# Four window-attention transformer layers with normalisation and MLP over images

A Trainium2 kernel in raw Bass, and a series of changes to it. Each change is traced through the code, then its result is given.

The kernel handles 16 images in four groups; a group has 128 pairs of windows, taken as 32 quads of four pairs, and passes through four layers of window attention and MLP. Each compute engine runs its own program, in which `quad_steps` unrolls the first and last iterations and loops over the rest, while `on(d)` lets one iteration work on several neighbouring quads at different stages. `pe` does the matmuls and transposes into the eight banks of `ps`; `act` applies activations and copies; `dve` adds bias, takes maxima, divides, adds residuals and gathers statistics; `pool` subtracts, finishes the statistics and normalizes the attention input from layer 1 on. Many SBUF buffers have two slots chosen by parity. Semaphores alone order the engines: a `Unit` turns a quad or pair into the count that its stage must have reached.

## The inputs

The reference program's inputs, by name, type and shape:

~~~text
x: float32 [16, 56, 56, 96]
L0_conv_mask_matrix: float32 [1024, 1, 49, 49]
L0_conv_norm1_scale: float32 [96]
L0_conv_norm1_bias: float32 [96]
L0_conv_qkv_w: float32 [96, 288]
L0_conv_qkv_b: float32 [288]
L0_conv_rel_bias_table: float32 [169, 12]
L0_conv_proj_w: float32 [96, 96]
L0_conv_proj_b: float32 [96]
L0_conv_norm2_scale: float32 [96]
L0_conv_norm2_bias: float32 [96]
L0_conv_mlp_w1: float32 [96, 384]
L0_conv_mlp_b1: float32 [384]
L0_conv_mlp_w2: float32 [384, 96]
L0_conv_mlp_b2: float32 [96]
L1_conv_norm1_w: float32 [96]
L1_conv_norm1_b: float32 [96]
L1_conv_qkv_w: float32 [96, 288]
L1_conv_qkv_b: float32 [288]
L1_conv_rel_bias_table: float32 [169, 12]
L1_conv_proj_w: float32 [96, 96]
L1_conv_proj_b: float32 [96]
L1_conv_norm2_w: float32 [96]
L1_conv_norm2_b: float32 [96]
L1_conv_mlp_w1: float32 [96, 384]
L1_conv_mlp_b1: float32 [384]
L1_conv_mlp_w2: float32 [384, 96]
L1_conv_mlp_b2: float32 [96]
L2_conv_norm1_w: float32 [96]
L2_conv_norm1_b: float32 [96]
L2_conv_qkv_w: float32 [288, 96]
L2_conv_qkv_b: float32 [288]
L2_conv_rel_bias_table: float32 [169, 12]
L2_conv_proj_w: float32 [96, 96]
L2_conv_proj_b: float32 [96]
L2_conv_norm2_w: float32 [96]
L2_conv_norm2_b: float32 [96]
L2_conv_fc1_w: float32 [384, 96]
L2_conv_fc1_b: float32 [384]
L2_conv_fc2_w: float32 [96, 384]
L2_conv_fc2_b: float32 [96]
L3_conv_ln1_g: float32 [96]
L3_conv_ln1_b: float32 [96]
L3_conv_qkv_w: float32 [96, 288]
L3_conv_qkv_b: float32 [288]
L3_conv_proj_w: float32 [96, 96]
L3_conv_proj_b: float32 [96]
L3_conv_rpb_table: float32 [169, 4]
L3_conv_ln2_g: float32 [96]
L3_conv_ln2_b: float32 [96]
L3_conv_fc1_w: float32 [96, 384]
L3_conv_fc1_b: float32 [384]
L3_conv_ln3_g: float32 [384]
L3_conv_ln3_b: float32 [384]
L3_conv_fc2_w: float32 [384, 96]
L3_conv_fc2_b: float32 [96]
~~~

## The kernel

This version passes the check below. Parts that the changes do not touch are left out, as marked.

~~~python
import numpy as np
import concourse.bass as bass
from concourse import mybir
from contextlib import ExitStack
F32 = mybir.dt.float32
ALU = mybir.AluOpType
ACT = mybir.ActivationFunctionType
AX = mybir.AxisListType
B, H, W, C = 16, 56, 56, 96
WS, SHIFT = 7, 3
N = WS * WS
NWR = H // WS
PAIRS_IMG = NWR * NWR // 2
ROW2 = 64
TOK = ROW2 + WS * WS
PAIR = 2 * N
IMGS = 4
GROUPS = B // IMGS
NP = IMGS * PAIRS_IMG
QUAD = 4
NQ = NP // QUAD
HID = 4 * C
HC = HID // 128
LAYERS = 4
EPS = 1e-5
HEADS = [12, 12, 12, 4]
KEYROW = 4 * N
TABLE = 2 * WS - 1
P = 128
# ... lines 30 to 45 left out
    def __init__(self, index, count, offset=0, pairs=0, pair_count=None):
        self.base, self.count, self.offset = index, count, offset
        self.pairs, self.pair_count = pairs, pair_count
        self.static = isinstance(index, int)
    def __add__(self, d):
        return Unit(self.base, self.count, self.offset + d, self.pairs, self.pair_count)
    def __sub__(self, d):
        return self + -d
    def pair(self, d):
        return Unit(self.pairs, self.pair_count, self.offset * QUAD + d)
    @property
    def index(self):
        return self.base + self.offset
    @property
    def done(self):
        return self.count + self.offset + 1
# ... lines 62 to 84 left out
def build(nc, d, x_in, out):
    ctx = ExitStack()
    with ctx:
        def sb(name, shape):
            return ctx.enter_context(nc.sbuf_tensor(name, shape, F32))
        def sem(name):
            return ctx.enter_context(nc.semaphore(name))
# ... lines 92 to 118 left out
        QT = sb("QT", [C, 2, QUAD, PAIR])
        room = sb("room", [P, 2 * QUAD * 2 * KEYROW])
        S = sb("S", [TOK, 2, 12 * N])
        mx = sb("mx", [TOK, 2, 12])
        PT = sb("PT", [PAIR, 2, 6, 2, N])
# ... lines 124 to 126 left out
        OT = sb("OT", [C + 1, QUAD, PAIR])
# ... lines 128 to 130 left out
        G = sb("G", [P, 2, HC, QUAD * PAIR])
# ... lines 132 to 139 left out
        ps = ctx.enter_context(nc.psum_tensor("ps", [P, 8, 512], F32))
# ... lines 141 to 180 left out
        O_BANK, Z_BANK, X_BANK = 5, 6, 7
# ... lines 182 to 186 left out
        LAYER_WAITS = LAYERS * NP
        LAYER_QUADS = LAYERS * NQ
        RSTD_PHASES = 2 * LAYERS - 2
        def quad_steps(eng, base, body, full=4):
            skew, unroll = 2, 2
            pbase = base * QUAD if isinstance(base, int) else eng.snap(base * QUAD)
            for i in range(-skew, full):
                body(Unit(0, base, i, 0, pbase), i, lambda d: 0 <= i + d < NQ)
            with eng.Fori(full, NQ - skew - unroll + 1, unroll) as r:
                n = eng.snap(base + r)
                r4 = eng.snap(r * QUAD)
                n4 = eng.snap(pbase + r4)
                nc.disable_value_cache = False
                for j in range(unroll):
                    body(Unit(r, n, j, r4, n4), j, lambda d: True)
                nc.disable_value_cache = True
            for i in range(NQ - skew, NQ + skew + 1):
                body(Unit(0, base, i, 0, pbase), i, lambda d: 0 <= i + d < NQ)
        def outputs_of(nh):
            width = 2 * (C // nh) + 2
            return ps[0:TOK, O_BANK, 0:QUAD * width * nh // 2].rearrange("p (j b n) -> p j b n", j=QUAD, n=width)
        def stand(eng):
            eng.sem_inc(s_stand, 1)
        def waits(eng):
            def wait(s, p):
                if not (p.static and p.index < 0):
                    eng.wait_ge(s, p.done)
            return wait
        def runs():
            A = NWR
# ... lines 217 to 245 left out
        def mask_quad(sp, g, q, slot):
            for w in range(2):
                src = bass.AP(d["L0_conv_mask_matrix"].tensor,
                              (g * NP + q * QUAD) * (2 * N * N) + w * N * N,
                              [[N, N], [2 * N * N, QUAD], [1, N]])
                sp.dma_start(mask0[ROW2 * w:ROW2 * w + N, slot, :, :], src).then_inc(s_mask[slot], 16)
        def mask_stream(sp, g):
            with sp.Fori(2, NQ, 2) as q:
                for j in range(2):
                    sp.wait_ge(a_mb, g * NP + q * QUAD + (j - 1) * QUAD)
                    mask_quad(sp, g, q + j, j)
        TOK_DMAS = len(list(runs()))
        LOADS = TOK_DMAS
        n_const = [0]
        def stage(l):
            return room[:, 12 * N * l:12 * N * l + HEADS[l] * N]
        def load_bias(eng, l, loaded):
            nh = HEADS[l]
            for r in range(WS):
                staged = stage(l)[WS * r:WS * (r + 1), :].rearrange("p (h a b) -> p h a b", h=nh, a=WS)
                for rk in range(WS):
                    src = bass.AP(d[names(l)["table"]].tensor, (r + rk) * TABLE,
                                  [[1, WS], [TABLE * TABLE, nh], [1, WS]])
                    eng.dma_start(staged[:, :, rk, :], src).then_inc(loaded, 16)
        @block.sync
        def _(sp):
            def load(dst, src):
                sp.dma_start(dst, src).then_inc(s_const, 16)
                n_const[0] += 16
# ... lines 275 to 282 left out
                def row(name):
                    return d[k[name]].rearrange("(a n) -> a n", a=1)
                def col(name):
                    return d[k[name]].rearrange("(n a) -> n a", a=1)
# ... lines 287 to 324 left out
        def _(pool):
# ... lines 326 to 338 left out
            for l in range(LAYERS):
                pool.dma_start(stage(l)[ROW2:ROW2 + N, :], stage(l)[0:N, :]).then_inc(s_bsec, 16)
            with pool.Fori(0, GROUPS) as g:
                xb = pool.snap((g % 2) * NP, min_val=0, max_val=NP)
                for l in range(LAYERS):
                    base = pool.snap(g * LAYER_QUADS + l * NQ)
                    mbase = base
                    def norm(k):
                        if l == 0:
                            pool.wait_ge(s_nm, g * 2 + k + 1)
                            pool.tensor_tensor(rstd[:, 0:IMGS], vpe[:, 0:IMGS], neghalf[:, 0:IMGS],
                                               ALU.pow).then_inc(s_pow, 1)
                    def token_rstd(first, phase):
                        count = (g * RSTD_PHASES + phase) * NQ
                        count = count + first.index // QUAD if first.static else pool.snap(count + first.index // QUAD)
                        four = bass.ds(first.index, QUAD)
                        pool.tensor_tensor(rstd[:, four], mv[:, four, 1], eps[:, :], ALU.add).then_inc(s_ve, 1)
                        pool.wait_ge(s_ve, count + 1)
                        stand(pool)
                        pool.tensor_tensor(rstd[:, four], rstd[:, four], neghalf[:, :], ALU.pow).then_inc(s_rstd, 1)
                    norm(0)
                    wait = waits(pool)
                    n = HEADS[l] * N
                    def masked(quad, j, s):
                        if s == 0:
                            loaded = (g * NQ + quad.index - j % 2 + 2) * 16
                            pool.wait_ge(s_mask[j % 2], loaded if quad.static else pool.snap(loaded))
                        masks_of = mask0[:, j % 2, s, :].unsqueeze(1).to_broadcast([TOK, 12, N])
                        pool.tensor_tensor(masked_bias[:, s % 2, :, :],
                                           bias[0][0:TOK, 0, :].rearrange("p (h k) -> p h k", k=N), masks_of,
                                           ALU.add).then_inc(a_mb, 1)
                    def attend(i, j, on):
                        for s in range(QUAD):
                            if l == 0 and s < 3 and on(0):
                                masked(i, j, s + 1)
                            if l == 0 and s == 3 and on(1):
                                masked(i + 1, j + 1, 0)
                            if on(0):
                                wait(a_mx, i.pair(s))
                                v = S[:, s % 2, 0:n].rearrange("p (h k) -> p h k", k=N)
                                m = mx[:, s % 2, 0:HEADS[l]].unsqueeze(2).to_broadcast([TOK, HEADS[l], N])
                                pool.tensor_tensor(v, v, m, ALU.subtract).then_inc(a_sub, 1)
                            if s == 0 and on(-3):
                                done = i - 3
                                wait(a_agg, done)
                                stand(pool)
                                pool.tensor_copy(mv[:, bass.ds(done.index * QUAD, QUAD), :],
                                                 agg[:, (j + 1) % 2, :, :]).then_inc(a_mv, 1)
                                if l > 0:
                                    wait(a_mv, done)
                                    token_rstd(Unit(done.index * QUAD, None), 2 * l - 1)
                            if s == 1 and l > 0 and on(2):
                                ahead = i + 2
                                four = bass.ds(ahead.index * QUAD, QUAD)
                                known = (g * RSTD_PHASES + 2 * l - 2) * NQ + ahead.index + 1
                                pool.wait_ge(s_rstd, known if i.static else pool.snap(known))
                                if on(1):
                                    wait(a_t1, i + 1)
                                pool.tensor_tensor(xn[:, :, :], x[:, bass.ds(xb + ahead.index * QUAD, QUAD), :],
                                                   mv[:, four, 0:1].to_broadcast([PAIR, QUAD, C]),
                                                   ALU.subtract).then_inc(a_xc, 1)
                            if s == 2 and l > 0 and on(2):
                                wait(a_xc, i + 2)
                                pool.tensor_tensor(xn[:, :, :], xn[:, :, :],
                                                   rstd[:, bass.ds((i + 2).index * QUAD, QUAD)].unsqueeze(2)
                                                   .to_broadcast([PAIR, QUAD, C]), ALU.mult).then_inc(a_xn, 1)
                    if l == 0:
                        pool.sem_inc(a_xc, NQ)
                    quad_steps(pool, base, attend, 4)
                    norm(1)
                    mwait = waits(pool)
                    def mlp(i, j0, on):
                        s = j0 % 2
                        if on(1):
                            p = i + 1
                            mwait(m_xn, p)
                            v = x[:, bass.ds(xb + p.index * QUAD, QUAD), :]
                            b = c2[0:PAIR, l, :].unsqueeze(1).to_broadcast([PAIR, QUAD, C])
                            pool.tensor_tensor(v, v, b, ALU.add).then_inc(m_c2, 1)
                        if l < LAYERS - 1 and on(-2):
                            mwait(m_mv, i - 2)
                            token_rstd(Unit((i - 2).index * QUAD, None), 2 * l)
                        if l == LAYERS - 1 and on(0):
                            pool.wait_ge(l_vp, g * NQ + i.index + 1)
                            pool.tensor_tensor(r3[:, s, :], vp3[:, s, :], neghalf[:, 0:QUAD],
                                               ALU.pow).then_inc(l_pow, 1)
                    quad_steps(pool, mbase, mlp)
        @block.scalar
        def _(act):
            act.wait_ge(s_memset, 2)
            load_bias(act, 0, s_braw0)
            act.wait_ge(s_const, n_const[0])
            with act.Fori(0, GROUPS) as g:
                xb = act.snap((g % 2) * NP, min_val=0, max_val=NP)
                for l in range(LAYERS):
                    base = act.snap(g * LAYER_QUADS + l * NQ)
                    mbase = base
                    wait = waits(act)
                    nh = HEADS[l]
                    blocks = nh // 2
                    def attend(i, j, on):
                        o = (j + 1) % 2
                        kind = 0 if nh == 12 else 1
                        def key_slot(a):
                            return act.activation(
                                Kbd[:, o, :, :, a, :].rearrange("p j w n -> p (j w) n"),
                                Kps.rearrange("p (g n) -> p g n", n=N), ACT.Copy, scale=kmask[:, kind, a:a + 1])
                        for s in range(QUAD):
                            if l == 0 and s == 0 and on(2):
                                ahead = i + 2
                                act.wait_ge(s_nmr, g + 1)
                                if not i.static:
                                    stand(act)
                                if on(1):
                                    wait(a_t1, i + 1)
                                at = bass.ds(ahead.index * QUAD, 1)
                                act.activation(xn[:, :, :], x[:, bass.ds(xb + ahead.index * QUAD, QUAD), :],
                                               ACT.Identity, bias=nmr[:, at], scale=vpe[:, at]).then_inc(a_xn, 1)
                            e = (s + 1) % 2
                            prior = i.pair(s - 1)
# ... lines 459 to 475 left out
                            if s == 3 and on(2):
                                wait(a_t1, i + 2)
                                act.activation(hT[0:C, :, :, :, :].rearrange("p j w a n -> p (j w) a n"),
                                               XTps.rearrange("p (g n) -> p g n", n=N).unsqueeze(2)
                                               .to_broadcast([C, 2 * QUAD, 2, N]), ACT.Identity, bias=gb[:, l, 1:2],
                                               scale=gb[:, l, 0:1]).then_inc(a_ht, 1)
                            if has_prior:
# ... lines 483 to 485 left out
                                act.activation(
                                    PT[:, e, 0:blocks, :, :].rearrange("p (b t) w n -> p b (t w) n", b=banks),
                                    PTps[:, 0:banks, 0:2 * k, 0:N], ACT.Copy).then_inc(a_pte, 1)
                            if s == 1 and on(1):
                                key_slot(1)
# ... lines 491 to 495 left out
                    def mlp(i, j0, on):
                        s = j0 % 2
                        if on(1):
                            p, t = i + 1, (s + 1) % 2
                            mwait(m_t, p)
                            mwait(m_w1, p - 2)
                            act.activation(h4[0:C, t, :, :].rearrange("p a b -> p (a b)"),
                                           ps[0:C, t, 0:QUAD * PAIR], ACT.Identity,
                                           bias=gb[:, l, 3:4], scale=gb[:, l, 2:3]).then_inc(m_h, 1)
                        if on(0):
                            mwait(m_w1, i)
                            mwait(m_w2, i - 2)
                            func = ACT.Gelu_apprx_tanh if l == 0 else ACT.Gelu
                            act.activation(G[:, s, :, :], ps[:, 2:2 + HC, 0:QUAD * PAIR], func).then_inc(m_g, 1)
                    def mlp3(i, j0, on):
                        s = j0 % 2
# ... lines 512 to 535 left out
        def _(pe):
            pe.wait_ge(s_const, n_const[0])
            with pe.Fori(0, GROUPS) as g:
                for l in range(LAYERS):
                    base = pe.snap(g * LAYER_QUADS + l * NQ)
                    mbase = base
                    wait = waits(pe)
                    nh = HEADS[l]
                    blocks = nh // 2
                    Ops = outputs_of(nh)
                    def busy(bank, times):
                        for _ in range(times):
                            pe.matmul(ps[:, bank, :], ident[:, :], w2[:, :, :, :].rearrange("p l c n -> p (l c n)")[:, 0:512], start=True, stop=True)
                    def norm0(k):
                        for n in range(2):
                            busy(0, 4)
                            pe.wait_ge(s_avg, g * 8 + 4 * k + 2 * n + 1)
                            pe.matmul(ps[0:PAIR, X_BANK, 0:IMGS], average[:, :], isum[:, :],
                                      start=True, stop=True).then_inc(s_avg, 1)
                    if l == 0:
                        norm0(0)
                    def attend(i, j, on):
                        t, o = j % 2, (j + 1) % 2
                        def project(dst, col, at):
                            return pe.matmul(dst.rearrange("p (g n) -> p g n", n=N), wqkv[:, l, col:col + C], at,
                                             start=True, stop=True)
                        def values(first):
                            for jj in range(2):
                                for w in range(2):
                                    twice = hT[:, first + jj, w, :, :].rearrange("p a n -> p (a n)")
                                    at = (2 * jj + w) * C
                                    last = pe.matmul(Vps[:, at:at + C], twice, wqkv[:, l, 2 * C:3 * C],
                                                     start=True, stop=True)
                            return last
                        tokens_of = hT[:, :, :, 0, :].rearrange("p j w n -> p (j w) n")
                        for s in range(QUAD):
# ... lines 572 to 590 left out
                            if on(-1) if s < 2 else on(0):
                                wait(a_pte, before)
                                p = (s + 2) % 4
                                if s == 2:
                                    wait(a_o, i - 1)
                                    wait(a_v0e, i)
                                if s == 0:
                                    wait(a_v2e, i - 1)
                                room_of = Vbd if nh == 12 else Vbd3
                                for b in range(blocks):
                                    for w in range(2):
                                        last = pe.matmul(Ops[ROW2 * w:ROW2 * w + N, p, b, :], PT[:, s % 2, b, w, :],
                                                         room_of[:, o if s < 2 else t, p, w, b, :],
                                                         start=True, stop=True)
                                if s == 1:
                                    last.then_inc(a_pv, 1)
                            if s == 0 and on(-2):
                                wait(a_ote, i - 2)
                                for p in range(QUAD):
                                    last = pe.matmul(Yps[:, C * p:C * (p + 1)], OT[:, p, :], wp[:, l, :],
                                                     start=True, stop=True)
                                last.then_inc(a_y, 1)
                            if s == 0 and on(1):
                                wait(a_ht, i + 1)
                                values(0).then_inc(a_v0, 1)
                            if s == 1 and on(1):
                                wait(a_res, i - 2)
                                project(Kps, C, tokens_of).then_inc(a_k, 1)
                                wait(a_v0e, i + 1)
                                project(XTps, 0, tokens_of).then_inc(a_q, 1)
                            if s == 2 and on(1):
                                wait(a_qe, i + 1)
                                values(2).then_inc(a_v2, 1)
                            if s == 3 and on(-1):
                                wait(a_o, i - 1)
                                if on(1):
                                    wait(a_ke, i + 1)
                                for p in range(QUAD):
                                    last = pe.transpose(OTps[:, P * p:P * p + TOK], Ot[:, p, :], ident[0:TOK, 0:TOK])
                                last.then_inc(a_ot, 1)
                            if s == 3 and on(2):
                                wait(a_xn, i + 2)
                                if on(1):
                                    wait(a_v2e, i + 1)
                                for p in range(QUAD):
                                    last = pe.transpose(XTps[:, PAIR * p:PAIR * (p + 1)], xn[:, p, :],
                                                        ident[0:PAIR, 0:PAIR])
                                last.then_inc(a_t1, 1)
                            if on(-1) if s == 0 else on(0):
                                wait(a_pte, before)
                                pe.transpose(ps[:, 3, 0:P], ident[:, :], ident[:, :])
                                wait(a_exp, prior)
                                for b in range(blocks):
                                    at = PTps[:, b // 3, 2 * (b % 3):2 * (b % 3) + 2, :]
                                    last = pe.transpose(at.rearrange("p w q -> p (w q)")[:, 0:TOK],
                                                        S[:, e, PAIR * b:PAIR * (b + 1)], ident[0:TOK, 0:TOK])
                                last.then_inc(a_pt, 1)
                    quad_steps(pe, base, attend, 4)
                    if l == 0:
                        norm0(1)
                    mwait = waits(pe)
                    lbase = g * NQ
                    def second(p, t):
                        mwait(m_g, p)
                        mwait(m_res, p - 2)
                        for j in range(QUAD):
                            for c in range(HC):
                                last = pe.matmul(ps[0:PAIR, 6 + t, C * j:C * (j + 1)],
                                                 G[:, t, c, PAIR * j:PAIR * (j + 1)], w2[:, l, c, :],
                                                 start=(c == 0), stop=(c == HC - 1))
                        last.then_inc(m_w2, 1)
                    def first(p, t, bank):
                        mwait(m_xn, p)
                        for j in range(QUAD):
                            last = pe.transpose(ps[0:C, bank, PAIR * j:PAIR * (j + 1)], xn4[:, t, j, :], ident[0:PAIR, 0:PAIR])
                        last.then_inc(m_t, 1)
                    def mlp(i, j0, on):
                        s = j0 % 2
                        o = (s + 1) % 2
                        if i.static and i.index < 0:
                            busy(5, 3)
                        if on(1):
                            mwait(m_h, i - 1)
                            first(i + 1, o, o)
                        if on(0):
                            mwait(m_h, i)
                            mwait(m_g, i - 1)
                            for c in range(HC):
                                last = pe.matmul(
                                    ps[:, 2 + c, 0:QUAD * PAIR], w1[:, l, P * c:P * (c + 1)],
                                    h4[:, s, :, :].rearrange("p a q -> p (a q)"),
                                    start=True, stop=True)
                            last.then_inc(m_w1, 1)
                        if on(-1):
                            second(i - 1, o)
                    def mlp3(i, j0, on):
                        s = j0 % 2
                        o = (s + 1) % 2
                        if on(1):
                            p = i + 1
                            mwait(m_h, p)
                            for j in range(QUAD):
                                k = (lbase + p.index) * QUAD + j
                                if not (p.static and p.index * QUAD + j < 2):
                                    pe.wait_ge(l_g, k - 1)
                                last = pe.matmul(ps[0:PAIR, 1 + j % 2, 0:HID], h4[:, o, j, :], w1[:, l, :],
                                                 start=True, stop=True).then_inc(l_w1, 1)
                            pe.wait_ge(l_w1, (lbase + p.index + 1) * QUAD)
                            pe.sem_inc(m_w1, 1)
                        if on(0):
                            pe.wait_ge(l_n, lbase + i.index + 1)
                            mwait(m_g, i - 1)
                            for j in range(QUAD):
                                for c in range(HC):
                                    last = pe.transpose(ps[:, 3 + c, PAIR * j:PAIR * (j + 1)],
                                                        gl[:, s, j, P * c:P * (c + 1)], ident[0:PAIR, 0:PAIR])
                            last.then_inc(l_t, 1)
                        if on(2):
                            mwait(m_h, i + 1)
                            first(i + 2, s, 0)
                        if on(-1):
                            second(i - 1, o)
                    quad_steps(pe, mbase, mlp3 if l == LAYERS - 1 else mlp)
        @block.vector
        def _(dve):
# ... lines 716 to 734 left out
            dve.wait_ge(s_tab, LAYERS)
            def stats(u, half, at, n, t, bn):
                stand(dve)
                for j in range(n):
                    last = dve.bn_stats(bst[:, t, j, :], x[:, half + (at + j), :])
                last.then_inc(bn, 1)
            def aggregate(u, n, t, bn, ag):
                dve.wait_ge(bn, u.done)
                stand(dve)
                for j in range(n):
                    last = dve.bn_aggr(agg[:, t, j, :], bst[:, t, j, :])
                last.then_inc(ag, 1)
            def keep(u, at, n, t, ag, kept):
                dve.wait_ge(ag, u.done)
                dve.tensor_copy(mv[:, bass.ds(at, n), :], agg[:, t, 0:n, :]).then_inc(kept, 1)
            def all_stats(u, half, at, n, t, bn, ag, kept):
                stats(u, half, at, n, t, bn)
                aggregate(u, n, t, bn, ag)
                keep(u, at, n, t, ag, kept)
            dve.wait_ge(s_x, 16 * LOADS)
            def load_stats(i, j, on):
                if on(0):
                    stats(i, 0, i.index * QUAD, QUAD, j % 2, x_bn)
                if on(-1):
                    aggregate(i - 1, QUAD, (j + 1) % 2, x_bn, x_agg)
                    keep(i - 1, (i - 1).index * QUAD, QUAD, (j + 1) % 2, x_agg, x_mv)
            quad_steps(dve, 0, load_stats, 2)
            with dve.Fori(0, GROUPS) as g:
                xb = dve.snap((g % 2) * NP, min_val=0, max_val=NP)
                next_xb = dve.snap(((g + 1) % 2) * NP, min_val=0, max_val=NP)
                for l in range(LAYERS):
# ... lines 766 to 773 left out
                    def norm(k):
                        if l > 0:
                            if k:
                                dve.wait_ge(s_rstd, (g * RSTD_PHASES + 2 * l) * NQ)
                                stand(dve)
                            return
                        if k:
                            dve.wait_ge(a_mv, base + NQ)
                        else:
                            dve.wait_ge(x_mv, (g + 1) * NQ)
                        done = g * 2 + k
                        chain = g * 8 + 4 * k
                        means = mv[:, :, 0].rearrange("p (i a) -> p i a", i=IMGS)
                        dev = vpe[:, :].rearrange("p (i a) -> p i a", i=IMGS)
                        imb = imean[:, :].unsqueeze(2).to_broadcast([PAIR, IMGS, PAIRS_IMG])
                        ch = g * 12 + 6 * k
                        dve.reduce_sum(isum[:, :], means, axis=AX.X).then_inc(s_avg, 1)
                        dve.wait_ge(s_avg, chain + 2)
                        dve.tensor_copy(imean[:, :], ps[0:PAIR, X_BANK, 0:IMGS]).then_inc(s_chain, 1)
                        dve.wait_ge(s_chain, ch + 1)
                        dve.tensor_tensor(dev, means, imb, ALU.subtract).then_inc(s_chain, 1)
                        dve.wait_ge(s_chain, ch + 2)
                        dve.tensor_tensor(vpe[:, :], vpe[:, :], vpe[:, :], ALU.mult).then_inc(s_chain, 1)
                        dve.wait_ge(s_chain, ch + 3)
                        dve.tensor_tensor(vpe[:, :], vpe[:, :], mv[:, :, 1], ALU.add).then_inc(s_chain, 1)
                        dve.wait_ge(s_chain, ch + 4)
                        dve.reduce_sum(isum[:, :], dev, axis=AX.X).then_inc(s_avg, 1)
                        dve.wait_ge(s_avg, chain + 4)
                        dve.tensor_scalar(vpe[:, 0:IMGS], ps[0:PAIR, X_BANK, 0:IMGS], EPS, None, ALU.add).then_inc(s_nm, 1)
                        dve.tensor_copy(means, imb).then_inc(s_chain, 1)
                        dve.wait_ge(s_pow, done + 1)
                        dve.tensor_copy(dev, rstd[:, 0:IMGS].unsqueeze(2).to_broadcast([PAIR, IMGS, PAIRS_IMG])
                                        ).then_inc(s_chain, 1)
                        dve.wait_ge(s_chain, ch + 6)
                        if k == 0:
                            dve.scalar_tensor_tensor(nmr[:, :], mv[:, :, 0], -1.0, vpe[:, :], ALU.mult,
                                                     ALU.mult).then_inc(s_nmr, 1)
                        stand(dve)
                    scale = vpe if l == 0 else rstd
                    def normed(dst, p):
                        return dve.tensor_scalar(dst, x[:, xb + p, :], mv[:, p, 0:1], scale[:, bass.ds(p, 1)],
                                                 ALU.subtract, ALU.mult)
                    norm(0)
                    Ops = outputs_of(nh)
                    if l in (0, 3):
                        ones = Vbd if nh == 12 else Vbd3
                        dve.tensor_copy(ones[:, :, :, :, :, 2 * dh:2 * dh + 2].rearrange("p s j w t n -> p (s j w t) n"),
                                        vones[:, :].unsqueeze(1).to_broadcast([PAIR, 16 * blocks, 2]))
                    dve.memset(ps[:, O_BANK, :], 1.0).then_inc(s_ones, 1)
                    dve.wait_ge(s_ones, g * LAYERS + l + 1)
                    vb, vm = (Vbd, vmask[:, 0:16]) if nh == 12 else (Vbd3, vmask[:, 16:64])
                    def attend(i, j, on):
                        t, o = j % 2, (j + 1) % 2
                        def values(first):
                            return dve.tensor_tensor(
                                vb[:, o, first:first + 2, :, :, 0:2 * dh].rearrange("p j w t n -> p (j w t) n"),
                                Vps.rearrange("p (t n) -> p t n", n=2 * dh),
                                vm.unsqueeze(1).to_broadcast([PAIR, 4 * blocks, 2 * dh]), ALU.mult)
                        if l > 0 and on(0):
                            low = 2 * ((i.index % NWR + 1) // NWR)
                            if not i.static:
                                low = dve.snap(low, min_val=0, max_val=2)
                        for s in range(QUAD):
                            e = s % 2
                            if on(0):
                                u = i.pair(s)
                                if l == 0:
                                    b = masked_bias[:, e, :, :].rearrange("p h k -> p (h k)")
                                    dve.wait_ge(a_mb, g * NP + u.index + 1)
                                    if not i.static:
                                        stand(dve)
                                else:
                                    b = bias[l][0:TOK, bass.ds(low, 2), :][:, s // 3, :]
                                dst, scores = S[:, e, 0:n], Sps[:, 0, :]
                                if nh == 12:
                                    b, dst, scores = (b.rearrange("p (g n) -> p g n", g=3),
                                                      dst.rearrange("p (g n) -> p g n", g=3), Sps)
                                wait(a_sc, u)
                                dve.tensor_tensor(dst, scores, b, ALU.add).then_inc(a_bi, 1)
                                wait(a_bi, u)
                                dve.reduce_max(mx[:, e, 0:nh], S[:, e, 0:n].rearrange("p (h k) -> p h k", k=N),
                                               axis=AX.X).then_inc(a_mx, 1)
                            if s == 1 and on(-1):
                                wait(a_pv, i - 1)
                                dve.reciprocal(rec[:, 0:QUAD * nh].rearrange("p (t a) -> p t a", a=2),
                                               Ops[:, :, :, 2 * dh:2 * dh + 2].rearrange("p j t a -> p (j t) a")
                                               ).then_inc(a_rec, 1)
                                wait(a_rec, i - 1)
                                dve.tensor_tensor(
                                    Ot[:, :, :].rearrange("p j (t a n) -> p (j t) a n", t=blocks, a=2),
                                    Ops[:, :, :, 0:2 * dh].rearrange("p j t (a n) -> p (j t) a n", a=2),
                                    rec[:, 0:QUAD * nh].rearrange("p (t a) -> p t a", a=2).unsqueeze(3)
                                    .to_broadcast([TOK, QUAD * blocks, 2, dh]), ALU.mult).then_inc(a_o, 1)
                            if s == 0 and on(-2):
                                wait(a_y, i - 2)
                                v = x[:, bass.ds(xb + (i - 2).index * QUAD, QUAD), :]
                                dve.tensor_tensor(v, Yps.rearrange("p (a c) -> p a c", c=C), v,
                                                  ALU.add).then_inc(a_res, 1)
                            if s == 0 and on(1):
                                wait(a_v0, i + 1)
                                values(0).then_inc(a_v0e, 1)
                            if s == 2 and on(1):
                                wait(a_v2, i + 1)
                                values(2).then_inc(a_v2e, 1)
                            if s == 3 and on(-2):
                                wait(a_res, i - 2)
                                if not (i.static and i.index < 4):
                                    wait(a_mv, i - 4)
                                stats(i - 2, xb, (i - 2).index * QUAD, QUAD, t, a_bn)
                                aggregate(i - 2, QUAD, t, a_bn, a_agg)
                    quad_steps(dve, base, attend, 4)
                    norm(1)
                    mwait = waits(dve)
                    lbase = dve.snap(g * NQ)
                    last_layer = l == LAYERS - 1
                    if last_layer:
                        dve.wait_ge(s_next, g + 1)
                        stand(dve)
                    next_count = dve.snap((g + 1) * NQ)
                    def mlp(i, j0, on):
                        s = j0 % 2
                        o = (s + 1) % 2
                        if last_layer and on(0):
                            dve.wait_ge(l_pow, lbase + i.index + 1)
                            for j in range(QUAD):
                                last = dve.tensor_scalar(gl[:, s, j, :], gl[:, s, j, :], mv3[:, s, j, 0:1],
                                                         r3[:, s, j:j + 1], ALU.subtract, ALU.mult)
                            last.then_inc(l_n, 1)
                        if on(2):
                            p = i + 2
                            mwait(m_t, p - 2)
                            for j in range(QUAD):
                                last = normed(xn4[:, s, j, :], p.index * QUAD + j)
                            last.then_inc(m_xn, 1)
                        if last_layer and on(1):
                            p = i + 1
                            for j in range(QUAD):
                                dve.wait_ge(l_g, (lbase + p.index) * QUAD + j + 1)
                                last = dve.bn_stats(bst[:, o, j, :], gl[:, o, j, :])
                            last.then_inc(l_bn, 1)
                            dve.wait_ge(l_bn, lbase + p.index + 1)
                            stand(dve)
                            for j in range(QUAD):
                                last = dve.bn_aggr(mv3[:, o, j, :], bst[:, o, j, :])
                            last.then_inc(l_mv, 1)
                            dve.wait_ge(l_mv, lbase + p.index + 1)
                            dve.tensor_scalar(vp3[:, o, :], mv3[:, o, :, 1], EPS, None, ALU.add).then_inc(l_vp, 1)
                        if last_layer and on(0):
                            u = Unit(0, next_count, i.index) if i.static else Unit(
                                i.base, dve.snap(next_count + i.base), i.offset)
                            all_stats(u, next_xb, i.index * QUAD, QUAD, s, x_bn, x_agg, x_mv)
                        if on(-1):
                            p = i - 1
                            mwait(m_w2, p)
                            mwait(m_c2, p)
                            v = x[:, bass.ds(xb + p.index * QUAD, QUAD), :]
                            dve.tensor_tensor(v, ps[0:PAIR, 6 + o, 0:QUAD * C].rearrange("p (a c) -> p a c", c=C), v,
                                              ALU.add).then_inc(m_res, 1)
                            if not last_layer:
                                mwait(m_res, p)
                                all_stats(p, xb, p.index * QUAD, QUAD, o, m_bn, m_agg, m_mv)
                    quad_steps(dve, mbase, mlp)
                dve.wait_ge(m_res, (g + 1) * (LAYERS * NQ))
                for s in (m_bn, m_agg, m_mv):
                    dve.sem_inc(s, NQ)
                dve.sem_inc(s_fin, 1)
_CONST = constants()
def kernel(**inputs):
# ... lines 942 to 945 left out
    def give(name, a):
        a = np.ascontiguousarray(a)
        arrays[name + "_dram"] = a
        d[name] = nc.dram_tensor(name + "_dram", a.shape, mybir.dt.from_np(a.dtype), kind="ExternalInput").ap()
# ... lines 950 to 959 left out
    out = nc.dram_tensor("out_0_dram", (B, H, W, C), F32, kind="ExternalOutput").ap()
# ... lines 961 to 964 left out
~~~

## The check

Each version is built for the chip and then run in the instruction-level simulator with its race detector on. The run must end, and the outputs must be finite and agree with the reference within bounds. A version can fail by a data race (a PSUM bank conflict among them), a semaphore race, a deadlock, NaN or inf, wrong values, a read of memory that it has not written, or a refusal by the build. The simulator fills memory that was never written with NaN and refuses most reads of bytes that still belong to an earlier tile.

## Change 1, to the kernel above

~~~diff
--- before.py
+++ after.py
@@ -645,6 +645,22 @@
                                     last = pe.transpose(at.rearrange("p w q -> p (w q)")[:, 0:TOK],
                                                         S[:, e, PAIR * b:PAIR * (b + 1)], ident[0:TOK, 0:TOK])
                                 last.then_inc(a_pt, 1)
+                            if on(-1) if s < 2 else on(0):
+                                wait(a_pte, before)
+                                p = (s + 2) % 4
+                                if s == 2:
+                                    wait(a_o, i - 1)
+                                    wait(a_v0e, i)
+                                if s == 0:
+                                    wait(a_v2e, i - 1)
+                                room_of = Vbd if nh == 12 else Vbd3
+                                for b in range(blocks):
+                                    for w in range(2):
+                                        last = pe.matmul(Ops[ROW2 * w:ROW2 * w + N, p, b, :], PT[:, s % 2, b, w, :],
+                                                         room_of[:, o if s < 2 else t, p, w, b, :],
+                                                         start=True, stop=True)
+                                if s == 1:
+                                    last.then_inc(a_pv, 1)
                     quad_steps(pe, base, attend, 4)
                     if l == 0:
                         norm0(1)
@@ -667,8 +683,6 @@
                     def mlp(i, j0, on):
                         s = j0 % 2
                         o = (s + 1) % 2
-                        if i.static and i.index < 0:
-                            busy(5, 3)
                         if on(1):
                             mwait(m_h, i - 1)
                             first(i + 1, o, o)
~~~

The change adds, after the transposes that raise `a_pt`, a second copy of the matmuls into `Ops` with its waits and its rise of `a_pv`, and drops `busy(5, 3)` from `mlp`. Two things are to be checked: whether `a_pv` rises once per quad with no write to `Ops` while `dve` reads it, and whether `mlp` needs nothing that `busy(5, 3)` wrote or ordered in bank 5.

`pe` fills `Ops` with `p = (s + 2) % 4`: slots 0 and 1 at steps 2 and 3, then slots 2 and 3 at steps 0 and 1 of the next iteration. `wait(a_pv, i - 1)` on `dve` asks for 1 at quad 0. After the change step 1 executes `last.then_inc(a_pv, 1)` in both copies.

At iteration 1 the first copy of step 1 raises `a_pv` to 1, and `dve` starts `dve.reciprocal` over all four slots. `pe` goes on to the second copy, which writes slot 3 again. Between the copies it waits on `a_v0e`, `a_pte` and `a_exp`, never on `a_rec` or `a_o`, by which `dve` reports its reads. A `pe` write and a `dve` read therefore meet unordered in bank 5. A second fault comes later: `a_pv` then stands at 2, quad 1's target, before quad 1 is computed.

`busy(5, 3)` has no semaphore. `mlp` uses banks 0 and 1, 2 to 4 and 6 and 7, so it loses nothing. The race lies in `attend`.

Verdict: it fails with a data race.

Result: the version failed with a data race.

~~~text
PsumBankConflict: PSUM bank conflict (core 0): DVE READ(ps) and the earlier PE WRITE(ps) both use PSUM bank 5, partitions 0-31, and nothing orders them: the earlier instruction is PE instruction #224 and engine DVE is only synchronized with PE instructions through #210. Two engines may not access one 2048-byte PSUM bank within the same 32-partition quadrant at the same time, reads included and whether or not their bytes overlap (here partitions 0-48 on PE and 0-112 on DVE): the bank is one single-ported RAM per partition and the hardware does not arbitrate. On trn2 the NEFF runs to completion and NRT reports TRAINIUM_NC_ERROR_TYPE_PSUM_COLLISION (NRT_EXEC_COMPLETED_WITH_ERR, code 1004), a colliding read can return corrupted data and a colliding Activation or DVE write is mostly dropped; measured for every pairing of a PE write, an Activation read or write and a DVE read or write in one block, clean across quadrants and across banks. Order the two with a semaphore wait, or put them on different banks. (neuron-cc's scheduler fences such pairs, in a pass concourse does not run; Tile serializes the accesses to each PSUM bank.)
[cut]
~~~

## Change 2, to the kernel above

~~~diff
--- before.py
+++ after.py
@@ -638,7 +638,6 @@
                                 last.then_inc(a_t1, 1)
                             if on(-1) if s == 0 else on(0):
                                 wait(a_pte, before)
-                                pe.transpose(ps[:, 3, 0:P], ident[:, :], ident[:, :])
                                 wait(a_exp, prior)
                                 for b in range(blocks):
                                     at = PTps[:, b // 3, 2 * (b % 3):2 * (b % 3) + 2, :]
~~~

The change removes the transpose of `ident` into `ps[:, 3, 0:P]` that `pe` issues between `wait(a_pte, before)` and `wait(a_exp, prior)`. Two things are to be checked: whether the remaining transposes write every element of `PTps` that `act` copies into `PT`, and whether the two waits, now adjacent, both still hold those transposes until `PTps` is free and `S` is ready.

For each block, the transpose of `S[:, e, PAIR * b:PAIR * (b + 1)]` yields 98 partitions by `TOK` = 113 columns: window 0 from column 0, window 1 in 49 columns from `ROW2` = 64. `act` copies `PTps[:, 0:banks, 0:2 * k, 0:N]`, 49 columns per window, so each copied column comes from these transposes. The removed one wrote columns 0 to 127 of bank 3, a single bank, while with twelve heads `b // 3` spreads the six blocks over two. Blocks outside bank 3 take their values from their own transposes alone, so the same transposes need no help from the removed instruction in bank 3.

`act` attaches `a_pte` to its copy out of `PTps`, and `wait(a_pte, before)` keeps the next transposes behind that copy. `wait(a_exp, prior)` keeps them behind the exponentials in `S`. Both waits remain in `pe`'s stream ahead of `for b in range(blocks)`. The removed transpose carried no `then_inc`, and `last.then_inc(a_pt, 1)` still rises once per step, so every count and both holds stand.

Verdict: it passes the check.

Result: the version passed the check.

## Change 3, on top of change 2

~~~diff
--- before.py
+++ after.py
@@ -644,6 +644,22 @@
                                     last = pe.transpose(at.rearrange("p w q -> p (w q)")[:, 0:TOK],
                                                         S[:, e, PAIR * b:PAIR * (b + 1)], ident[0:TOK, 0:TOK])
                                 last.then_inc(a_pt, 1)
+                            if on(-1) if s < 2 else on(0):
+                                wait(a_pte, before)
+                                p = (s + 2) % 4
+                                if s == 2:
+                                    wait(a_o, i - 1)
+                                    wait(a_v0e, i)
+                                if s == 0:
+                                    wait(a_v2e, i - 1)
+                                room_of = Vbd if nh == 12 else Vbd3
+                                for b in range(blocks):
+                                    for w in range(2):
+                                        last = pe.matmul(Ops[ROW2 * w:ROW2 * w + N, p, b, :], PT[:, s % 2, b, w, :],
+                                                         room_of[:, o if s < 2 else t, p, w, b, :],
+                                                         start=True, stop=True)
+                                if s == 1:
+                                    last.then_inc(a_pv, 1)
                     quad_steps(pe, base, attend, 4)
                     if l == 0:
                         norm0(1)
@@ -666,8 +682,6 @@
                     def mlp(i, j0, on):
                         s = j0 % 2
                         o = (s + 1) % 2
-                        if i.static and i.index < 0:
-                            busy(5, 3)
                         if on(1):
                             mwait(m_h, i - 1)
                             first(i + 1, o, o)
~~~

The change repeats the block of matmuls from `PT` into `Ops` at the end of each step of `attend` on `pe`, and deletes the `busy(5, 3)` call in `mlp`. Two things are to be checked: whether bank 5 reaches `mlp` in a correct state without `busy`, and whether each count of `a_pv` that `dve` waits for means that all writes to that quad's `Ops` are finished.

`busy(5, 3)` issued `start=True` matmuls into bank 5 and carried no semaphore. `mlp` transposes into banks 0 and 1, writes `ps[:, 2 + c, 0:QUAD * PAIR]`, which with `HC` = 3 is banks 2 to 4, and sums the second product in banks 6 and 7; `act` reads banks 0 to 4. Bank 5 holds no operand of `mlp`, so the deletion takes nothing away.

`a_pv` rises under `if s == 1:` on the last of the twelve matmuls into slot 3 of `Ops`. The version it starts from issues them once. Now the same step issues the projections and six transposes after that rise, then all twelve matmuls again. For quad 0 the first rise meets the count 1 of `wait(a_pv, i - 1)`, and `dve.reciprocal` reads bank 5.

The repeated block's wait at step 1, `wait(a_pte, before)`, was already passed by the first block; `wait(a_o, i - 1)` applies at step 2. The second writes to slot 3 therefore run unordered beside the read. The doubled rise also puts `a_pv` one more quad ahead with each quad, which matters from quad 1 on.

Verdict: it fails with a data race.

Result: the version failed with a data race.

~~~text
PsumBankConflict: PSUM bank conflict (core 0): DVE READ(ps) and the earlier PE WRITE(ps) both use PSUM bank 5, partitions 0-31, and nothing orders them: the earlier instruction is PE instruction #219 and engine DVE is only synchronized with PE instructions through #206. Two engines may not access one 2048-byte PSUM bank within the same 32-partition quadrant at the same time, reads included and whether or not their bytes overlap (here partitions 0-48 on PE and 0-112 on DVE): the bank is one single-ported RAM per partition and the hardware does not arbitrate. On trn2 the NEFF runs to completion and NRT reports TRAINIUM_NC_ERROR_TYPE_PSUM_COLLISION (NRT_EXEC_COMPLETED_WITH_ERR, code 1004), a colliding read can return corrupted data and a colliding Activation or DVE write is mostly dropped; measured for every pairing of a PE write, an Activation read or write and a DVE read or write in one block, clean across quadrants and across banks. Order the two with a semaphore wait, or put them on different banks. (neuron-cc's scheduler fences such pairs, in a pass concourse does not run; Tile serializes the accesses to each PSUM bank.)
[cut]
~~~

## Change 4, to the kernel above

~~~diff
--- before.py
+++ after.py
@@ -872,15 +872,18 @@
                             if s == 0 and on(1):
                                 wait(a_v0, i + 1)
                                 values(0).then_inc(a_v0e, 1)
+                            if s == 1 and on(2):
+                                if on(1):
+                                    wait(a_t1, i + 1)
+                                for p in range(QUAD):
+                                    last = normed(xn[:, p, :], (i + 2).index * QUAD + p)
+                                last.then_inc(a_xn, 1)
                             if s == 2 and on(1):
                                 wait(a_v2, i + 1)
                                 values(2).then_inc(a_v2e, 1)
                             if s == 3 and on(-2):
                                 wait(a_res, i - 2)
-                                if not (i.static and i.index < 4):
-                                    wait(a_mv, i - 4)
-                                stats(i - 2, xb, (i - 2).index * QUAD, QUAD, t, a_bn)
-                                aggregate(i - 2, QUAD, t, a_bn, a_agg)
+                                all_stats(i - 2, xb, (i - 2).index * QUAD, QUAD, t, a_bn, a_agg, a_mv)
                     quad_steps(dve, base, attend, 4)
                     norm(1)
                     mwait = waits(dve)
~~~

The change makes `dve` normalize each quad into `xn` and raise `a_xn`, and replaces `stats` and `aggregate` in `attend` by `all_stats`, which also copies `agg` to `mv` and raises `a_mv`. Two things are to be checked: whether `xn` has one writer and `a_xn` one rise per quad, and whether `mv` has one writer and `a_mv` one rise per quad.

In layer 0 `act` writes `xn` for quad `i + 2` at step 0 and raises `a_xn`; in later layers `pool` does so. The added `dve` block has no test of `l`, so `xn` gets two writers and `a_xn` two rises per quad.

Take group 0, layer 0, iteration -2. `act` waits for `s_nmr`, which `dve` raised in `norm(0)`, and writes quad 0; `on(1)` is false, since `i + 1` is -1. `dve` goes on past its own `s_ones`. At -2 its work under `on(0)`, `on(1)`, `on(-1)` and `on(-2)` is off, so it reaches step 1, skips `wait(a_t1, i + 1)` for the same reason and writes `xn[:, 0, :]` of quad 0. `s_nmr` precedes both writes, and neither waits for the other: a race on `xn`.

`mv` fails too. `keep` in `all_stats` copies `agg` to `mv` and raises `a_mv`, while `pool` still does both. That second fault needs `on(-2)` at step 3, first true at iteration 2, so the collision on `xn` is met first.

Verdict: it fails with a data race.

Result: the version failed with a data race.

~~~text
RaceCondition: Single-core race (core 0)
WRITE(xn) without proper synchronization with prior op WRITE(xn) which is Activation instruction #50, but this WRITE is only synchronized with Activation instructions through #0.
Prior Instruction I-14634 : ACT Activation out=[dt.float32@xn_set:[[384, 98], [1, 384]]] in=[dt.float32@x_set:R[Activation_tmp_14632][[24576, 98], [1, 384]], dt.float32@nmr_set:[[128, 98], [1, 1]], dt.float32@vpe_set:[[128, 98], [1, 1]], 0] func=ActivationFunctionType.Identity  update:S[xn_ready]++1
[cut]
~~~
